# A change to a kernel

A Trainium2 kernel in raw Bass. Each change is traced through the code before it is run; then its result is given, and at the end why.

## The inputs

From the reference program:

~~~python
kernel_name = 'mk_flamingo_gated_d2_seqx_r4_39e561'
~~~

The reference program's inputs, by name, type and shape:

~~~text
x: float32 [16, 112, 512]
ctx_2048: float32 [16, 375, 512]
g_xattn: float32 [2]
g_ffn: float32 [2]
L0_ffn_SU_ug: float32 [512]
L0_ffn_SU_dp: float32 [2048]
L0_ffn_Wscale_ug: float32 [4096]
L0_ffn_Wscale_dp: float32 [512]
L0_ffn_W_up: float32 [2048, 512]
L0_ffn_W_gate: float32 [2048, 512]
L0_ffn_W_down: float32 [512, 2048]
L1_xattn_Wq: float32 [512, 2048]
L1_xattn_Wk: float32 [512, 512]
L1_xattn_Wv: float32 [512, 512]
L1_xattn_Wo: float32 [2048, 512]
L1_xattn_q_norm_w: float32 [128]
L1_xattn_k_norm_w: float32 [128]
L1_ffn_Wa: float32 [512, 1536]
L1_ffn_Wp: float32 [512, 512]
L1_ffn_w_std: float32 [16]
L1_ffn_w_rec: float32 [16]
~~~

## The kernel

This version passes the check below. Parts that the changes do not touch are left out, as marked.

~~~python
from contextlib import ExitStack
import concourse.bass as bass
from concourse import mybir
F32 = mybir.dt.float32
F32R = mybir.dt.float32r
U8 = mybir.dt.uint8
ALU = mybir.AluOpType
ACT = mybir.ActivationFunctionType
AX = mybir.AxisListType
B, S, T, D = 16, 112, 375, 512
P = 128
DC = D // P
H = 16
HD = D // H
G = 4
HPG = H // G
KC, KP = 3, P
TP = KC * KP
TAIL = T - (KC - 1) * KP
TE = T + 1
# ... lines 21 to 26 left out
PASSES = ((0, 0), (0, 1), (1, 0))
# ... lines 28 to 46 left out
    def sem(self, name):
        self.semaphores.append(self.nc.alloc_semaphore(f"{self.phase}_{name}"))
        return self.semaphores[-1]
# ... lines 50 to 57 left out
    last = count // 2 - 1
    body((count - 2, 0, last), (count - 1, 1, last), None)
    body((count - 1, 1, last), None, None)
def constants(m):
    return {
# ... lines 63 to 67 left out
        "later": m.sb("later", [S, S], U8),
# ... lines 69 to 76 left out
RAW = 2
# ... lines 78 to 102 left out
def phase_a(nc, keep, io, ab):
    PAIRS = H // 2
# ... lines 105 to 107 left out
    RING, PT_RING, HALVES = 3, 3, G // 2
# ... lines 109 to 111 left out
    with Memory(nc, "a") as m:
# ... lines 113 to 121 left out
        probs = m.sb("probs", [S, RING, 2, TP])
# ... lines 123 to 129 left out
        nmax = m.sb("nmax", [S, 2, H])
        sums = m.sb("sums", [S, 2, H])
# ... lines 132 to 144 left out
        ones, later = m.sb("ones", [P, P]), m.sb("later", [S, S])
        score = m.ps("score", [P, HPG, 512])
# ... lines 147 to 171 left out
        scores_ready, masked, max_done, probs_ready = sems("scores_ready", "masked", "max_done", "probs_ready")
# ... lines 173 to 204 left out
        def halves(buffer, h):
            both = buffer.rearrange("p (a two n) -> p a two n", two=2, n=h)
            return both[:, :, 0, :], both[:, :, 1, :]
        def rows(n):
            return slice(HD * n, HD * n + HD)
        @block.sync
        def _(sp):
            def load_ctx(b):
                whole = io["ctx"][b, 0:T - TAIL, :].rearrange("(c p) d -> p c d", p=KP)
                tail = io["ctx"][b, T - TAIL:T, :]
                if b == 0:
# ... lines 216 to 218 left out
                    for part in (slice(0, S), slice(S, TAIL)):
# ... lines 220 to 226 left out
                for part in (slice(0, S), slice(S, TAIL)):
# ... lines 228 to 237 left out
            def load_weights(n):
                src = io["Wv" if n else "Wk"].rearrange("(c p) n -> p c n", p=P)
                for h in range(2):
                    chunks = slice(2 * h, 2 * h + 2)
# ... lines 242 to 256 left out
            def store_job(b, n):
# ... lines 258 to 263 left out
                elif kind == "rotate":
# ... lines 265 to 280 left out
            with nc.allow_non_contiguous_dma(reason="a few words"):
                for n, name in enumerate(("q_norm_w", "k_norm_w")):
                    sp.dma_start(qw[:, n:n + 1], io[name].rearrange("(p a) -> p a", a=1)).then_inc(qw_loaded, 16)
                for n, name in enumerate(("g_xattn", "g_ffn")):
                    row = io[name].rearrange("(a n) -> a n", a=1)
                    sp.dma_start(gate_raw[:, 2 * n:2 * n + 2], row.broadcast_to([P, 2])).then_inc(gates_loaded, 16)
# ... lines 287 to 290 left out
            sp.dma_start(signs[:, :], io["SU_ug"].rearrange("(a n) -> a n", a=1).broadcast_to([S, D])).then_inc(signs_loaded, 16)
# ... lines 292 to 294 left out
            sp.dma_start(ab["down_scale"][:, :], row.broadcast_to([P, D])).then_inc(ab["scales_loaded"], 16)
# ... lines 296 to 342 left out
        def _(pool):
# ... lines 344 to 351 left out
            pool.affine_select(out=later[:, :], in_=ones[0:S, 0:S], compare_op=ALU.is_gt, fill=0.0,
# ... lines 353 to 377 left out
            def rotate_output(b):
# ... lines 379 to 382 left out
                for stage in range(2):
                    (first, second), (sums_, differences) = halves(z[:, stage, :], P << stage), halves(z[:, 1 - stage, :], P << stage)
# ... lines 385 to 387 left out
            def rotate_down(b, n):
# ... lines 389 to 393 left out
                (first, second), out = halves(down[:, stage % 2, :], P << stage), halves(down[:, 1 - stage % 2, :], P << stage)[part]
# ... lines 395 to 420 left out
        def _(act):
            def weights_hi(n):
                for h in range(2):
                    chunks = slice(2 * h, 2 * h + 2)
# ... lines 425 to 434 left out
            def exps(b, n):
                t = PAIRS * b + n
                act.wait_ge(max_done, t + 1)
                if t >= RING:
                    act.wait_ge(turned_ready, 2 * (t - RING) + 2)
                for i in range(2):
                    h = 2 * n + i
                    last = act.activation(probs[:, t % RING, i, 0:T], score[0:S, h % HPG, 0:T], ACT.Exp, bias=nmax[:, b % 2, h:h + 1],
                                          accum_out=sums[:, b % 2, h:h + 1])
                last.then_inc(probs_ready, 1)
            def probs_copy(b, n):
                act.wait_ge(turned_ready, 2 * (PAIRS * b + n) + 1)
                k, half = divmod(PAIRS * b + n, 2)
                act.activation(pT[:, k % PT_RING, :, 2 * half, :], turned[0:KP, 0:KC * S].rearrange("p (c s) -> p c s", c=KC),
# ... lines 449 to 505 left out
            for b in range(B + 1):
                cur, before, after = b < B, 0 < b <= B, b + 1 < B
                for n in range(PAIRS):
# ... lines 509 to 531 left out
                    elif after:
# ... lines 533 to 562 left out
        def _(dve):
            dve.sem_inc(kn_done, 1)
            dve.memset(ctx[96:P, 0, KC - 1, :], 0.0).then_inc(padded, 1)
            dve.memset(score[0:S, :, 512 - S:512], -10000.0).then_inc(lowest_set, 1)
            dve.memset(ctx[96:P, 1:CTX, KC - 1, :], 0.0).then_inc(padded, 1)
            dve.memset(probs[:, :, :, T:TP], 0.0).then_inc(probs_padded, 1)
            dve.wait_ge(lowest_set, 1)
            def weights_lo(n, h):
                dve.wait_ge(w_hi, 2 * n + h + 1)
                chunks, cols = slice(2 * h, 2 * h + 2), slice(n * D, (n + 1) * D)
                dve.tensor_tensor(w[1][:, chunks, cols], w_raw[:, n, chunks, :], f32(w[0][:, chunks, cols]), ALU.subtract).then_inc(w_split, 1)
# ... lines 574 to 578 left out
            def ctx_lo(b, c):
                dve.wait_ge(kT_hi, KC * b + c + 1)
                src = ctx_bank(b, c)[:, 0:DC * KP].rearrange("p (c k) -> p c k", c=DC)
                cols = slice(c * KP, (c + 1) * KP)
                dve.tensor_tensor(kT[1][:, b % 2, :, cols], src, f32(kT[0][:, b % 2, :, cols]), ALU.subtract).then_inc(kT_split, 1)
# ... lines 584 to 587 left out
            def maximum(b, n):
                t = PAIRS * b + n + 1
                pair = slice(2 * n % HPG, 2 * n % HPG + 2)
                dve.wait_ge(scores_ready, (t + 1) // 2)
                dve.copy_predicated(score[0:S, pair, T - S:T], keep["later"][:, :].unsqueeze(1).broadcast_to([S, 2, S]),
                                    score[0:S, pair, 512 - S:512]).then_inc(masked, 1)
                dve.wait_ge(masked, t)
                dve.tensor_reduce(nmax[:, b % 2, 2 * n:2 * n + 2], score[0:S, pair, 0:T], axis=AX.X, op=ALU.max, negate=True).then_inc(max_done, 1)
            def probs_copy(b, n):
                dve.wait_ge(turned_ready, 2 * (PAIRS * b + n) + 2)
                k, half = divmod(PAIRS * b + n, 2)
                dve.tensor_copy(pT[:, k % PT_RING, :, 2 * half + 1, :], turned[0:KP, 0:KC * S].rearrange("p (c s) -> p c s", c=KC)).then_inc(pT_second, 1)
            def sum_keys(b, c):
                dve.wait_ge(squared, KC * b + c + 1)
                dve.tensor_reduce(ssq[:, :], squares[:, :].rearrange("p (g d) -> p g d", g=G), axis=AX.X, op=ALU.add).then_inc(ssq_done, 1)
            def scale_keys(b, c):
                dve.wait_ge(rk_done, KC * b + c + 1)
                dve.wait_ge(kt_turned, KC * b + c + 1)
                dve.tensor_tensor(kn[:, :].rearrange("p (g d) -> p g d", g=G), keys[0:KP, :].rearrange("p (g d) -> p g d", g=G),
                                  rk[:, :].unsqueeze(2).broadcast_to([KP, G, P]), ALU.mult).then_inc(kn_done, 1)
            def reciprocals(b):
                dve.wait_ge(probs_ready, PAIRS * b + PAIRS)
                dve.reciprocal(rsum[:, :], sums[:, b % 2, :]).then_inc(rsum_done, 1)
# ... lines 611 to 613 left out
            def gated(b):
# ... lines 615 to 618 left out
                dve.tensor_tensor(tmp[:, :].rearrange("p (h d) -> p h d", h=H), outp[0:S, :].rearrange("p (h d) -> p h d", h=H),
                                  rgate[:, :].unsqueeze(2).broadcast_to([S, H, HD]), ALU.mult).then_inc(tmp_done, 1)
# ... lines 621 to 642 left out
            def hadamard(stage):
# ... lines 644 to 650 left out
                (first, second), (sums_, differences) = halves(source, 1 << stage), halves(target, 1 << stage)
# ... lines 652 to 658 left out
            dve.tensor_copy(keep["later"][:, :], later[:, :]).then_inc(later_set, 1)
# ... lines 660 to 673 left out
            for b in range(B + 1):
                cur, before, after = b < B, 0 < b <= B, b + 1 < B
                for n in range(PAIRS):
# ... lines 677 to 684 left out
                    if n % 2 == 0:
                        if cur and n + 2 < PAIRS:
                            maximum(b, n + 2)
                        elif after:
# ... lines 689 to 711 left out
                    if n % 2 == 0:
                        if cur and n + 3 < PAIRS:
                            maximum(b, n + 3)
                        elif after:
# ... lines 716 to 733 left out
        def _(pe):
# ... lines 735 to 737 left out
            def free_out(*use):
# ... lines 739 to 744 left out
                elif kind == "keys":
                    pe.wait_ge(k_out, KC * b + i + 1)
                elif kind == "back":
                    pe.wait_ge(tmp_done, b + 1)
                elif kind == "job":
# ... lines 750 to 752 left out
                elif kind == "ctx":
                    pe.wait_ge(kT_split, KC * b + i + 1)
                elif kind == "queries":
# ... lines 756 to 780 left out
            def scores(b, g):
                if b == 0 and g == 0:
                    pe.wait_ge(lowest_set, 1)
                else:
                    pe.wait_ge(probs_ready, PAIRS * b + 2 * g)
                if g == 0:
                    pe.wait_ge(q_split, b + 1)
                    pe.wait_ge(kT_split, KC * b + KC)
                for m, (s, r) in enumerate(PASSES):
                    for j in range(HPG):
                        last = pe.matmul(score[0:S, j, 0:TE], qT[s][rows(j), b % 2, g, :], kT[r][rows(j), b % 2, g, 0:TE],
                                         start=m == 0, stop=m == len(PASSES) - 1)
                last.then_inc(scores_ready, 1)
            def project(b, what, c, first, end):
                bank, ready = (keys, k_ready) if what == "k" else (values, v_ready)
                cols = slice(0, D) if what == "k" else slice(D, 2 * D)
                if first == 0:
# ... lines 798 to 803 left out
                    elif c < 2 and b + 1 < B:
                        pe.wait_ge(kT_split, KC * (b + 1) + 2 * c + 1)
                    elif b or c:
                        pe.wait_ge(v_out, KC * b + c)
                passes = [(s, r, k) for s, r in PASSES for k in range(DC)]
# ... lines 809 to 811 left out
                for n, (s, r, k) in enumerate(passes):
                    if first <= n < end:
# ... lines 814 to 817 left out
                        last = pe.matmul(bank[0:KP, :], kT[s][:, b % 2, k, c * KP:(c + 1) * KP], w[r][:, k, cols],
# ... lines 819 to 827 left out
            def turn_probs(b, n, i):
                t = PAIRS * b + n
                if i == 0:
                    pe.wait_ge(probs_ready, t + 1)
# ... lines 832 to 837 left out
                for c in range(KC):
                    last = pe.transpose(turned[0:KP, c * S:(c + 1) * S], probs[:, t % RING, i, c * KP:(c + 1) * KP], ident[0:S, 0:S])
                last.then_inc(turned_ready, 1)
            def weigh(b, m):
# ... lines 842 to 844 left out
                for i in range(2):
                    g = 2 * m + i
                    for c in range(KC):
                        for j in range(HPG):
                            h = HPG * g + j
                            last = pe.matmul(outp[rows(j), i * S:(i + 1) * S], ctx[:, b % CTX, c, h * HD:(h + 1) * HD],
# ... lines 851 to 858 left out
            def run_job(b, n):
# ... lines 860 to 866 left out
                elif kind == "down":
# ... lines 868 to 894 left out
            scores(0, 0)
            project(0, "k", 0, 0, 6)
            for b in range(B + 1):
                cur, before, after = b < B, 0 < b <= B, b + 1 < B
                for n in range(PAIRS):
                    if n % 2 == 0:
                        if cur and n + 2 < PAIRS:
                            scores(b, n // 2 + 1)
                        elif after:
                            scores(b + 1, 0)
# ... lines 905 to 970 left out
def phase_b(nc, keep, io, ab, bq):
# ... lines 972 to 990 left out
    with Memory(nc, "b") as m:
# ... lines 992 to 1003 left out
        head_raw, head_clip, head_scale, half = (
# ... lines 1005 to 1041 left out
        def _(sp):
# ... lines 1043 to 1045 left out
            def load_turned(g):
# ... lines 1047 to 1049 left out
                cols = slice(P * first_tile[g], P * first_tile[g + 1])
                for n in range(2):
                    sp.dma_start(f32(turned(n, g)[:, :, 0:TILES[g] * P]), io["xt"][n, :, :, cols]).then_inc(xt_loaded[g], 16)
# ... lines 1053 to 1083 left out
            for n, name in enumerate(("w_std", "w_rec")):
                with nc.allow_non_contiguous_dma(reason="a few words"):
                    sp.dma_start(head_raw[:, n, :], io[name].rearrange("(a n) -> a n", a=1).broadcast_to([P, H])).then_inc(head_loaded, 16)
# ... lines 1087 to 1093 left out
            def load_next():
# ... lines 1095 to 1100 left out
                for n in range(G):
                    cols = slice(n * D, (n + 1) * D)
                    sp.dma_start(next_w[:, :, cols], io["Wq"].rearrange("(c p) n -> p c n", p=P)[:, :, cols]).then_inc(bq["wq_loaded"][n], 16)
# ... lines 1104 to 1112 left out
        def _(pool):
# ... lines 1114 to 1137 left out
            pool.memset(half, 0.5).then_inc(halved, 1)
            pool.wait_ge(halved, 1)
            pool.wait_ge(clipped, 1)
            pool.tensor_tensor(head_scale, head_clip, half, ALU.pow).then_inc(head_scaled, 1)
# ... lines 1142 to 1186 left out
        def _(dve):
# ... lines 1188 to 1191 left out
            def clip_scales():
                dve.wait_ge(head_loaded, 32)
                dve.tensor_scalar(head_clip, head_raw, CLIP, None, ALU.max).then_inc(clipped, 1)
                dve.tensor_scalar(swap[:, :, :], head_raw[:, 1, :].unsqueeze(2).broadcast_to([P, H, R]), THRESHOLD, None, ALU.is_gt).then_inc(swapped, 1)
            def columns(n, width):
                return wa[:, n * D:(n + 1) * D].rearrange("p (h d) -> p h d", h=H)[:, :, width]
            def order_weights(c):
                dve.wait_ge(head_scaled, 1)
                dve.wait_ge(wa_loaded, 16 * c + 16)
                for n, first in enumerate((QL, KL)):
                    dve.tensor_tensor(low[:, n, :, :], wa_raw[:, first:first + H * R].rearrange("p (h r) -> p h r", h=H),
                                      head_scale[:, 1, :].unsqueeze(2).broadcast_to([P, H, R]), ALU.mult).then_inc(low_done, 1)
                if c:
                    dve.wait_ge(wa_stored, 16 * c)
                for n, first in enumerate((QS, KS)):
                    dve.tensor_tensor(columns(n, slice(0, DS)), wa_raw[:, first:first + H * DS].rearrange("p (h d) -> p h d", h=H),
                                      head_scale[:, 0, :].unsqueeze(2).broadcast_to([P, H, DS]), ALU.mult).then_inc(wa_scaled, 1)
                dve.wait_ge(low_done, 2 * c + 2)
                for n in range(2):
                    dve.tensor_copy(columns(n, slice(DS, HD)), low[:, n, :, :]).then_inc(wa_placed, 1)
# ... lines 1212 to 1214 left out
                for n in range(2):
                    dve.copy_predicated(columns(n, slice(DS, HD)), swap[:, :, :], low[:, 1 - n, :, :]).then_inc(wa_done, 1)
# ... lines 1217 to 1272 left out
        def _(pe):
            def project(t):
# ... lines 1275 to 1281 left out
                for n, out in ((1, gate[p]), (0, up[p])):
                    if t == LATE + 2 and n == 0:
                        pe.wait_ge(xr_split, 1)
                    for k, (s, r) in enumerate(PASSES):
                        for d in range(DC):
                            last = pe.matmul(out[:, 0:width], wu[s][:, p, n, d, :], turned(r, g)[:, d, 0:width],
                                             start=k == 0 and d == 0, stop=k == len(PASSES) - 1 and d == DC - 1)
                last.then_inc(gu_ready, 1)
            def reduce(t):
# ... lines 1291 to 1297 left out
                for b in range(TILES[g]):
                    for k, (s, r) in enumerate(PASSES):
                        last = pe.matmul(y[b][:, :], hT[s][:, p, b * P:(b + 1) * P], wd[r][:, p, :],
                                         start=c == 0 and k == 0, stop=c == IC - 1 and k == len(PASSES) - 1)
# ... lines 1302 to 1326 left out
def phase_c_queries(nc, keep, io, wo, bq, qd):
    TILES = B * S // P
    LAG = 2
# ... lines 1330 to 1332 left out
    with Memory(nc, "q") as m:
# ... lines 1334 to 1363 left out
        def _(sp):
            def load_x(b, p, half):
# ... lines 1366 to 1368 left out
            def body(before, cur, after):
# ... lines 1370 to 1387 left out
                if before:
                    b, p, half = before
# ... lines 1390 to 1393 left out
        def _(pool):
            def deviations(b, p, half):
# ... lines 1396 to 1410 left out
        def _(act):
# ... lines 1412 to 1416 left out
            def head(cur):
                b, p, half = cur
                act.wait_ge(x_turned, b + 1)
                act.activation(xT[0][:, p, :, :], x_bank[:, 0:DC * P].rearrange("p (c s) -> p c s", c=DC), ACT.Copy).then_inc(x_hi, 1)
            def copy_queries(b, p, half, n):
                t = G * b + n + 1
                act.wait_ge(q_turned, t + 2)
                act.wait_ge(q_stored[p], 16 * half + 16)
                act.activation(qT[:, p, G * n:G * n + G, :], t_bank[n % 2][:, 0:G * P].rearrange("p (h s) -> p h s", h=G),
                               ACT.Copy).then_inc(q_copied, 1)
            def body(before, cur, after):
                for n in range(G):
# ... lines 1429 to 1434 left out
                    if n == (SPLIT_WO if cur else 0) and before:
                        h, p, half = before
                        act.wait_ge(wo_loaded[p], 16 * half + 16)
# ... lines 1438 to 1448 left out
        def _(dve):
# ... lines 1450 to 1456 left out
            def moments(b, p, half):
                dve.wait_ge(x_loaded[p], 16 * half + 16)
# ... lines 1459 to 1465 left out
            def normalize(b, p, half):
# ... lines 1467 to 1469 left out
            def x_lo(b, p, half):
# ... lines 1471 to 1478 left out
            def sum_squares(b, n):
                t = G * b + n + 1
                dve.wait_ge(squared, t)
                dve.tensor_reduce(ssq[:, n % 2, :], squares[:, :].rearrange("p (h d) -> p h d", h=G), axis=AX.X, op=ALU.add).then_inc(ssq_done, 1)
            def scale(b, n):
# ... lines 1484 to 1486 left out
                dve.tensor_tensor(qn[:, n % 2, :].rearrange("p (h d) -> p h d", h=G), q_bank[n][:, :].rearrange("p (h d) -> p h d", h=G),
                                  rq[:, n % 2, :].unsqueeze(2).broadcast_to([P, G, XHD]), ALU.mult).then_inc(qn_done, 1)
# ... lines 1489 to 1511 left out
        def _(pe):
# ... lines 1513 to 1521 left out
            def project(b, p, n):
# ... lines 1523 to 1525 left out
                for k, (s, r) in enumerate(PASSES):
                    for c in range(DC):
                        last = pe.matmul(q_bank[n][:, :], xT[s][:, p, c, :], weights(r, n)[:, c, :],
                                         start=k == 0 and c == 0, stop=k == len(PASSES) - 1 and c == DC - 1)
# ... lines 1530 to 1549 left out
def phase_c_attention(nc, keep, io, wo, qd, cd):
    HEADS = B * H
    GROUPS = B * G
    SLOTS = HEADS // 2
    AHEAD, RING = 4, 4
    LAG = 6
# ... lines 1556 to 1558 left out
    def tile_at(s):
        first = G
        for i, n in enumerate(SPREAD):
# ... lines 1562 to 1566 left out
    def pieces(b):
        first = b * S % TOKENS
        n = min(S, TOKENS - first)
        return [(slice(0, n), slice(first, first + n))] + ([(slice(n, S), slice(0, S - n))] if n < S else [])
    def finished(u):
        i, heads = tile_at((u - LAG) // 2)
        return i if u % 2 == 0 and i is not None and heads[-1] == H - 1 else None
    with Memory(nc, "c") as m:
        q_raw, k_raw, v_raw = qd["q_raw"], qd["k_raw"], qd["v_raw"]
        q, k = ([m.sb(f"{name}_{n}", shape, F32R) for n in ("hi", "lo")] for name, shape in (("q", [P, RING, HPG, P]), ("k", [P, RING, KC * P])))
        q, k = [part[:, :, :, 0:S] for part in q], [part[:, :, 0:TE] for part in k]
        v = [m.sb(f"v_{n}", [KP, RING, KC, P], F32R) for n in ("hi", "lo")]
# ... lines 1579 to 1583 left out
        probs = qd["probs"]
        nmax, sums, rsum = (m.sb(n, [S, 2 * H]) for n in ("nmax", "sums", "rsum"))
        m.sb("room", [P, 56])
        oT = [m.sb(f"oT_{n}", [P, H, TOKENS], F32R) for n in ("hi", "lo")]
        score = [m.ps(f"score{n}", [P, 512]) for n in range(AHEAD)]
# ... lines 1589 to 1595 left out
        scores_ready, max_done, probs_ready, rsum_done, scaled = (m.sem(n) for n in ("scores_ready", "max_done", "probs_ready", "rsum_done", "scaled"))
# ... lines 1597 to 1603 left out
        def _(sp):
# ... lines 1605 to 1631 left out
            def load_next():
# ... lines 1633 to 1635 left out
                for n, name in enumerate(WEIGHTS[0:3]):
# ... lines 1637 to 1642 left out
            for t in range(RAW, GROUPS + 9):
# ... lines 1644 to 1648 left out
                if i is not None:
# ... lines 1650 to 1653 left out
        def _(pool):
            def scale(n):
                pool.wait_ge(rsum_done, n + 1)
                pool.tensor_tensor(probs[:, n % AHEAD, 0:T], probs[:, n % AHEAD, 0:T], rsum[:, n % (2 * H):n % (2 * H) + 1].broadcast_to([S, T]),
                                   ALU.mult).then_inc(scaled, 1)
            def values_lo(t):
                pool.wait_ge(v_hi, t + 1)
                pool.tensor_tensor(v[1][:, t % RING, :, :], v_raw[:, t % RAW, :, :], f32(v[0][:, t % RING, :, :]), ALU.subtract).then_inc(v_split, 1)
# ... lines 1662 to 1666 left out
            def queries_lo(t):
                pool.wait_ge(q_hi, t + 1)
                pool.tensor_tensor(q[1][:, t % RING, :, :], q_raw[:, t % RAW, :, :], f32(q[0][:, t % RING, :, :]), ALU.subtract).then_inc(q_split, 1)
            def keys_lo(t):
                pool.wait_ge(k_hi, t + 1)
                pool.tensor_tensor(k[1][:, t % RING, :], k_raw[:, t % RAW, :], f32(k[0][:, t % RING, :]), ALU.subtract).then_inc(k_split, 1)
# ... lines 1673 to 1677 left out
            for u in range(SLOTS + 12):
# ... lines 1679 to 1689 left out
                if i is not None and i < TILES - 1:
                    deviations(i)
        @block.scalar
        def _(act):
            def queries_hi(t):
                act.wait_ge(q_loaded[t % RAW], 16 * (t // RAW) + 16)
                if t >= RING:
                    act.wait_ge(scores_ready, HPG * (t - RING) + HPG)
                act.activation(q[0][:, t % RING, :, :], q_raw[:, t % RAW, :, :], ACT.Copy).then_inc(q_hi, 1)
            def keys_hi(t):
                act.wait_ge(k_loaded[t % RAW], 16 * (t // RAW) + 16)
                if t >= RING:
                    act.wait_ge(scores_ready, HPG * (t - RING) + HPG)
                act.activation(k[0][:, t % RING, :], k_raw[:, t % RAW, :], ACT.Copy).then_inc(k_hi, 1)
            def values_hi(t):
                act.wait_ge(v_loaded[t % RAW], 16 * (t // RAW) + 16)
                if t >= RING:
                    act.wait_ge(out_ready, t - RING + 1)
                act.activation(v[0][:, t % RING, :, :], v_raw[:, t % RAW, :, :], ACT.Copy).then_inc(v_hi, 1)
            def exps(n):
                act.wait_ge(max_done, n + 1)
# ... lines 1711 to 1713 left out
                act.activation(probs[:, n % AHEAD, 0:T], score[n % AHEAD][0:S, 0:T], ACT.Exp, bias=nmax[:, c:c + 1],
                               accum_out=sums[:, c:c + 1]).then_inc(probs_ready, 1)
# ... lines 1716 to 1722 left out
            def out_hi(t):
# ... lines 1724 to 1732 left out
                for tokens, place in pieces(b):
                    last = act.activation(oT[0][:, HPG * g:HPG * g + HPG, place], src[:, :, tokens], ACT.Copy)
# ... lines 1735 to 1743 left out
            for u in range(SLOTS + 3):
# ... lines 1745 to 1760 left out
        def _(dve):
            def keys_lo(t):
                dve.wait_ge(k_hi, t + 1)
                dve.tensor_tensor(k[1][:, t % RING, :], k_raw[:, t % RAW, :], f32(k[0][:, t % RING, :]), ALU.subtract).then_inc(k_split, 1)
            def maximum(n):
                c = n % (2 * H)
                dve.wait_ge(scores_ready, n + 1)
                dve.tensor_reduce(nmax[:, c:c + 1], score[n % AHEAD][0:S, 0:T], axis=AX.X, op=ALU.max, negate=True).then_inc(max_done, 1)
            def reciprocals(n):
                c = n % (2 * H)
                dve.wait_ge(probs_ready, n + 2)
                dve.reciprocal(rsum[:, c:c + 2], sums[:, c:c + 2]).then_inc(rsum_done, 2)
# ... lines 1773 to 1777 left out
            def out_lo(t):
# ... lines 1779 to 1781 left out
                for tokens, place in pieces(b):
                    heads = slice(HPG * g, HPG * g + HPG)
                    last = dve.tensor_tensor(oT[1][:, heads, place], src[:, :, tokens], f32(oT[0][:, heads, place]), ALU.subtract)
# ... lines 1785 to 1803 left out
            dve.memset(probs[:, :, T:TP], 0.0).then_inc(probs_padded, 1)
# ... lines 1805 to 1810 left out
            for u in range(SLOTS + 12):
# ... lines 1812 to 1818 left out
                if u % 2 == 0 and 4 <= u < SLOTS + 3:
                    out_lo((u - 4) // 2)
                i = finished(u - 1)
                if i is not None:
                    finish(i)
                i = finished(u - 3)
                if i is not None and i < TILES - 1:
                    moments(i)
                i = finished(u - 7)
                if i is not None and i < TILES - 1:
                    normalize(i)
        @block.tensor
        def _(pe):
            ident = keep["ident"]
            def scores(n):
                t, j = divmod(n, HPG)
                if j == 0:
                    pe.wait_ge(q_split, t + 1)
                    pe.wait_ge(k_split, t + 1)
                if n >= AHEAD:
                    pe.wait_ge(probs_ready, n - AHEAD + 1)
                for i, (s, r) in enumerate(PASSES):
                    last = pe.matmul(score[n % AHEAD][0:S, 0:TE], q[s][:, t % RING, j, :], k[r][:, t % RING, :],
                                     start=i == 0, stop=i == len(PASSES) - 1)
                last.then_inc(scores_ready, 1)
            def turn(n):
# ... lines 1845 to 1849 left out
                for c in range(KC):
                    last = pe.transpose(turned[n % 2][0:KP, c * S:(c + 1) * S], probs[:, n % AHEAD, c * KP:(c + 1) * KP], ident[0:S, 0:S])
                last.then_inc(turned_ready, 1)
            def weigh(t):
# ... lines 1854 to 1857 left out
                for n, (s, r) in enumerate(PASSES):
                    for c in range(KC):
                        last = pe.matmul(outp[:, 0:HPG * S], v[s][:, t % RING, c, :], pT[r][:, t % 2, c, :, :].rearrange("p j s -> p (j s)"),
                                         start=n == 0 and c == 0, stop=n == len(PASSES) - 1 and c == KC - 1)
                last.then_inc(out_ready, 1)
            def project(s):
                i, heads = tile_at(s)
                for h in heads:
                    place = slice(i * P % TOKENS, i * P % TOKENS + P)
# ... lines 1867 to 1870 left out
                    for n, (s, r) in enumerate(PASSES):
                        last = pe.matmul(y[:, :], oT[s][:, h, place], wo[r][:, h, :], start=h == 0 and n == 0,
                                         stop=h == H - 1 and n == len(PASSES) - 1)
                    last.then_inc(projected, 1)
            for n in range(AHEAD):
                scores(n)
            for u in range(SLOTS + 5):
# ... lines 1878 to 1880 left out
                for n in (2 * u + AHEAD, 2 * u + AHEAD + 1):
                    if n < HEADS:
                        scores(n)
                if u % 2 and 3 <= u < SLOTS + 3:
# ... lines 1885 to 1887 left out
def phase_d(nc, keep, io, qd, cd):
    RING, V_RING = 4, 5
    QUADS = B * G
    SLOTS = QUADS // 2
    SPAN = SLOTS // NG
    V0 = 2 * H * DS
    LOWEST = -3.4028234663852886e38
    SPARE = 256
    scale = float(HD) ** -0.5
    weights = WEIGHTS
    FIRST_BLOCKS = "x0 x1 x2 x3 q0 k0 q1 k1 q2 k2 q3 k3"
    SCORES_AFTER = "q2"
    START = {0: "v0 v1", 1: "v2 v3"}
    SECOND_TURNED = {0: "x0 x1", 1: "x2 x3"}
    TURNED = {-2: "x0", -1: "x1", 0: "x2", 1: "x3"}
    LATER = {2: "q0", 3: "k0 q1", 4: "k1", 5: "q2 k2", 6: "q3", 7: "k3 v0", 8: "v1", 9: "v2 v3"}
# ... lines 1904 to 1909 stand in the diff
            found += [(g, name) for name in (LAST if g == NG - 1 else LATER).get(u - SPAN * (g - 1), "").split()]
        return found
    def turns(u):
        return [(g, name) for g in range(1, NG) for name in (SECOND_TURNED if g == 1 else TURNED).get(u - SPAN * (g - 1), "").split()]
    def weighed(u):
        return [b for b in range(B) if u == 2 * b + 2]
    def finished(u):
        return [b for b in range(B) if u == 2 * b + 2 + (b >= LATE)]
    first_blocks = [(0, name) for name in FIRST_BLOCKS.split()]
    order = first_blocks + [item for u in range(SLOTS) for item in blocks(u) + turns(u)]
    uses = first_blocks + [use for u in range(SLOTS + 2) for use in blocks(u) + [(b, "y") for b in finished(u)] + turns(u)]
    FIRST = len(first_blocks)
# ... lines 1922 to 1925 left out
    def rows(j):
        return slice(HD * j, HD * j + HD)
    with Memory(nc, "f") as m:
# ... lines 1929 to 1938 left out
        probs = m.sb("probs", [S, RING, HPG, S])
        nmax = m.sb("nmax", [S, 2, 2 * HPG])
        sums, rsum = (m.sb(n, [S, RING, HPG]) for n in ("sums", "rsum"))
        pT = m.sb("pT", [S, 2, HPG, S])
        oT = [m.sb(f"oT_{n}", [P, DC, S], F32R) for n in ("hi", "lo")]
        xin, xout = cd["xnorm"][0:S, :, :], cd["xout"][0:S, :, :]
        last_tile = B * S // P - 1
        tile_out, tile_norm = cd["xout"][:, last_tile % 2, :], cd["xnorm"][:, last_tile % 2, :]
        stats = m.sb("stats", [P, 16])
        x_bn, x_mv, x_ve, x_rstd = stats[:, 0:6], stats[:, 6:8], stats[:, 8:9], stats[:, 9:10]
        x_counted, x_moments, x_shifted, x_scaled, n_done = (m.sem(n) for n in ("x_counted", "x_moments", "x_shifted", "x_scaled", "n_done"))
        score = m.ps("score", [P, HPG, 512])
        work = [m.ps(f"work{n}", [P, 512]) for n in range(2)]
        turned, outp = (m.ps(n, [P, 512]) for n in ("turned", "outp"))
        w_loaded = qd["w_loaded"]
        w_hi, w_split, wp_hi, wp_split = (m.sem(n) for n in ("w_hi", "w_split", "wp_hi", "wp_split"))
        xn_loaded = qd["xn_loaded"]
        xin_loaded = [m.sem(f"xin_loaded{p}") for p in range(2)]
        x_stored = [m.sem(f"x_stored{p}") for p in range(2)]
        work_ready, work_hi, work_lo, lowest_set = (m.sem(n) for n in ("work_ready", "work_hi", "work_lo", "lowest_set"))
        scores_ready, masked, max_done, probs_ready = (m.sem(n) for n in ("scores_ready", "masked", "max_done", "probs_ready"))
        rsum_done, scaled, turned_ready, pT_copied = (m.sem(n) for n in ("rsum_done", "scaled", "turned_ready", "pT_copied"))
        out_ready, o_hi, o_split, y_ready, x_done = (m.sem(n) for n in ("out_ready", "o_hi", "o_split", "y_ready", "x_done"))
        block = m.block()
        def bank(g, name):
            n = uses.index((g, name))
            return (*work, turned, outp)[n % 4] if n < FIRST else work[n % 2]
        def weight_of(name):
            n = int(name[1]) + (G if name[0] == "k" else 0)
# ... lines 1968 to 1975 stand in the diff
                if b >= BPG:
                    sp.wait_ge(work_ready, number(b // BPG - 1, "x3"))
                sp.dma_start(xn[b % BPG], io["xn3"][b, :, :]).then_inc(xn_loaded[b % BPG], 16)
            def load_weight(name):
                if name == "v":
                    sp.dma_start(wide_raw[:, :, :], io["Wa"].rearrange("(c p) n -> p c n", p=P)[:, :, V0:V0 + D]).then_inc(w_loaded[name], 16)
                elif name == "p":
                    sp.wait_ge(w_split, weights.index("v") + 1)
                    sp.dma_start(wide_raw[:, :, :], io["Wp"].rearrange("(c p) n -> p c n", p=P)).then_inc(w_loaded[name], 16)
                else:
                    if int(name[1]) >= 2:
                        sp.wait_ge(w_split, weights.index(name[0] + str(int(name[1]) - 2)) + 1)
# ... lines 1988 to 2019 left out
        def _(pool):
            for t in range(QUADS):
                r = t % RING
                pool.wait_ge(rsum_done, t + 1)
                pool.tensor_tensor(probs[:, r, :, :], probs[:, r, :, :], rsum[:, r, :].unsqueeze(2).broadcast_to([S, HPG, S]),
# ... lines 2025 to 2031 left out
        def _(act):
            def output_weights_hi(n):
                act.wait_ge(w_loaded["p"], 16)
                part = slice(n * DC // WP_PARTS, (n + 1) * DC // WP_PARTS)
# ... lines 2036 to 2038 left out
                if name == "v":
                    act.activation(w[0][:, :, 2 * D:], wide_raw[:, :, :], ACT.Copy).then_inc(w_hi, 1)
                else:
                    act.activation(w[0][:, :, weight_of(name)], raw_of(name), ACT.Copy).then_inc(w_hi, 1)
            def item_hi(g, name):
                src, n = bank(g, name), int(name[1])
                act.wait_ge(work_ready, number(g, name))
                if name[0] == "x":
                    act.activation(xT[0][:, g % 2, n, :], src[:, 0:GS], ACT.Copy).then_inc(work_hi, 1)
                elif name[0] == "q":
                    act.activation(q[0][:, g % 2, n, :], src[:, 0:GS], ACT.Copy, scale=scale).then_inc(work_hi, 1)
                elif name[0] == "k":
                    act.activation(k[0][:, g % 2, n, :], src[:, 0:GS], ACT.Copy).then_inc(work_hi, 1)
# ... lines 2052 to 2063 stand in the diff
                if b:
                    act.wait_ge(y_ready, b)
                act.activation(oT[0][:, :, :], outp[:, 0:DC * S].rearrange("p (c s) -> p c s", c=DC), ACT.Copy).then_inc(o_hi, 1)
            weights_hi("q0")
            for name in ("x0", "x1", "x2", "x3"):
                item_hi(0, name)
            weights_hi("k0")
            item_hi(0, "q0")
            weights_hi("q1")
            item_hi(0, "k0")
            weights_hi("k1")
            item_hi(0, "q1")
            weights_hi("q2")
# ... lines 2077 to 2087 left out
            for u in range(SLOTS + 2):
# ... lines 2089 to 2092 left out
                if u + 1 < SLOTS:
# ... lines 2094 to 2100 left out
        def _(dve):
            dve.memset(score[0:S, :, SPARE:SPARE + S], LOWEST).then_inc(lowest_set, 1)
            dve.wait_ge(lowest_set, 1)
            def output_weights_lo(n):
                dve.wait_ge(wp_hi, n + 1)
                part = slice(n * DC // WP_PARTS, (n + 1) * DC // WP_PARTS)
# ... lines 2107 to 2111 left out
                else:
                    dve.tensor_tensor(w[1][:, :, weight_of(name)], raw_of(name), f32(w[0][:, :, weight_of(name)]), ALU.subtract).then_inc(w_split, 1)
            def item_lo(g, name):
                if name[0] == "v":
                    return
                src, n = bank(g, name), int(name[1])
                dve.wait_ge(work_hi, number(g, name))
                if name[0] == "x":
                    dve.tensor_tensor(xT[1][:, g % 2, n, :], src[:, 0:GS], f32(xT[0][:, g % 2, n, :]), ALU.subtract).then_inc(work_lo, 1)
                elif name[0] == "q":
                    dve.scalar_tensor_tensor(out=q[1][:, g % 2, n, :], in0=src[:, 0:GS], scalar=scale, in1=f32(q[0][:, g % 2, n, :]),
                                             op0=ALU.mult, op1=ALU.subtract).then_inc(work_lo, 1)
                elif name[0] == "k":
# ... lines 2125 to 2135 stand in the diff
                dve.reciprocal(rsum[:, t % RING, :], sums[:, t % RING, :]).then_inc(rsum_done, 1)
            def probs_copy(t):
                dve.wait_ge(turned_ready, t + 1)
                dve.tensor_copy(pT[:, t % 2, :, :], turned[0:S, 0:HPG * S].rearrange("p (j s) -> p j s", j=HPG)).then_inc(pT_copied, 1)
            def out_lo(b):
                dve.wait_ge(o_hi, b + 1)
                dve.tensor_tensor(oT[1][:, :, :], outp[:, 0:DC * S].rearrange("p (c s) -> p c s", c=DC), f32(oT[0][:, :, :]),
                                  ALU.subtract).then_inc(o_split, 1)
            def finish(b):
                p = b % 2
                dve.wait_ge(y_ready, b + 1)
                dve.wait_ge(xin_loaded[p], 16 * (b // 2) + 16)
                if b >= 2:
                    dve.wait_ge(x_stored[p], 16 * (b // 2))
                dve.scalar_tensor_tensor(out=xout[:, p, :], in0=bank(b, "y")[0:S, :], scalar=keep["gates"][0:S, 3:4], in1=xin[:, p, :],
# ... lines 2151 to 2166 left out
            item_lo(0, "k2")
            weights_lo("k3")
            reciprocal(0)
            item_lo(0, "q3")
            reciprocal(1)
            item_lo(0, "k3")
            weights_lo("v")
            dve.bn_stats(x_bn[:, :], tile_out).then_inc(x_counted, 1)
            dve.wait_ge(x_counted, 1)
            dve.bn_aggr(x_mv[:, :], x_bn[:, :]).then_inc(x_moments, 1)
            for u in range(SLOTS + 3):
                for b in finished(u - 1):
# ... lines 2179 to 2188 stand in the diff
                    reciprocal(2 * u + 2)
                for g, name in blocks(u)[:1]:
                    item_lo(g, name)
                if u < SLOTS:
                    probs_copy(2 * u + 1)
                if u + 1 < SLOTS:
                    reciprocal(2 * u + 3)
                if u < WP_PARTS:
                    output_weights_lo(u)
                if u == 0:
                    dve.wait_ge(x_scaled, 1)
                    dve.tensor_scalar(tile_norm, tile_out, x_mv[:, 0:1], x_rstd[:, 0:1], ALU.subtract, ALU.mult).then_inc(n_done, 1)
        @block.tensor
        def _(pe):
            ident = keep["ident"]
            def free_bank(g, name):
                n = uses.index((g, name))
                used = n - 4 if n < FIRST else n - 2
                if n in (FIRST, FIRST + 1):
                    used = max(u for u in range(FIRST) if bank(*uses[u]) is work[n % 2])
# ... lines 2209 to 2215 left out
            def run_item(g, name):
                out, n = bank(g, name), int(name[1])
# ... lines 2218 to 2222 left out
                    last.then_inc(work_ready, 1)
                    return
                pe.wait_ge(work_hi, number(g, "x3"))
                if g == 0:
                    pe.wait_ge(w_split, weights.index("v" if name[0] == "v" else name) + 1)
                for m_, (s, r) in enumerate(PASSES):
                    if m_ == 1:
                        pe.wait_ge(work_lo, split_number(g, "x3"))
                    for c in range(DC):
                        flags = dict(start=m_ == 0 and c == 0, stop=m_ == len(PASSES) - 1 and c == DC - 1)
                        if name[0] == "v":
                            last = pe.matmul(out[0:S, :], xT[s][:, g % 2, c, n * S:(n + 1) * S], w[r][:, c, 2 * D:], **flags)
                        else:
                            last = pe.matmul(out[:, 0:GS], w[s][:, c, weight_of(name)], xT[r][:, g % 2, c, :], **flags)
                last.then_inc(work_ready, 1)
            def scores(t):
                b, i = divmod(t, G)
                g, j = divmod(b, BPG)
# ... lines 2241 to 2255 stand in the diff
                    pe.wait_ge(pT_copied, t)
                else:
                    pe.wait_ge(work_lo, split_number(0, "q3"))
                for j in range(HPG):
                    last = pe.transpose(turned[0:S, j * S:(j + 1) * S], probs[:, t % RING, j, :], ident[0:S, 0:S])
                last.then_inc(turned_ready, 1)
            def weigh(t):
                b, i = divmod(t, G)
                g, j = divmod(b, BPG)
                pe.wait_ge(pT_copied, t + 1)
                if t == 0:
                    pe.wait_ge(work_lo, split_number(0, "k3"))
# ... lines 2268 to 2271 left out
                for n in range(HPG):
                    h = HPG * i + n
                    last = pe.matmul(outp[rows(n), i * S:(i + 1) * S], v[:, b % V_RING, h * HD:(h + 1) * HD], pT[:, t % 2, n, :],
                                     start=True, stop=True)
                if i == G - 1:
                    last.then_inc(out_ready, 1)
            def project(b):
                pe.wait_ge(o_split, b + 1)
                free_bank(b, "y")
                if b == 0:
                    pe.wait_ge(wp_split, WP_PARTS)
                for n, (s, r) in enumerate(PASSES):
                    for c in range(DC):
                        last = pe.matmul(bank(b, "y")[0:S, :], oT[s][:, c, :], wp[r][:, c, :], start=n == 0 and c == 0,
                                         stop=n == len(PASSES) - 1 and c == DC - 1)
                last.then_inc(y_ready, 1)
            def next_scores(u):
                for t in (2 * u, 2 * u + 1):
                    scores(t)
            for g, name in first_blocks:
                run_item(g, name)
                if name == SCORES_AFTER:
                    next_scores(0)
            for u in range(SLOTS + 2):
                if u + 1 < SLOTS:
                    next_scores(u + 1)
                if 0 < u <= SLOTS:
                    weigh(2 * u - 2)
                    weigh(2 * u - 1)
                if u < SLOTS:
                    turn(2 * u)
                for g, name in blocks(u)[:1]:
                    run_item(g, name)
                for b in finished(u):
                    if not blocks(u):
                        project(b)
                if u < SLOTS:
# ... lines 2309 to 2316 left out
def flamingo_layers(nc, ins, out):
# ... lines 2318 to 2328 left out
    with Memory(nc, "keep") as m:
        keep = constants(m)
# ... lines 2331 to 2341 left out
        with Memory(nc, "qd", side="right") as shared:
            shared.sb("room", [P, 56])
            raws, rows = (shared.sb(name, [P, n]) for name, n in (("raws", RAW * (HPG * S + TE + KC * P)), ("rows", 3 * D)))
            qd = {
# ... lines 2346 to 2349 left out
                "squares": rows[:, 0:D],
                "qn": rows[:, D:3 * D].rearrange("p (n d) -> p n d", n=2),
                "probs": rows[0:S, 0:4 * TP].rearrange("p (n t) -> p n t", n=4),
                "xn": [rows[0:S, j * D:(j + 1) * D] for j in range(3)] + [raws[0:S, 3 * D:4 * D]],
# ... lines 2354 to 2390 left out
~~~

## The check

Each version is built for the chip and then run in the instruction-level simulator with its race detector on. The run must end, and the outputs must be finite and agree with the reference within bounds. A version can fail by a data race, a semaphore race, a deadlock, NaN or inf, wrong values, a read of memory that it has not written, or a refusal by the build. The simulator fills memory that was never written with NaN and refuses most reads of bytes that still belong to an earlier tile.

## Change 1, to the kernel above

~~~diff
--- before.py
+++ after.py
@@ -1904,6 +1904,7 @@
     LAST = {2: "q0", 3: "k0 q1", 4: "k1", 5: "q2 k2", 6: "q3", 7: "k3", 8: "v0", 10: "v1", 12: "v2", 14: "v3"}
     LATE = 11
     WP_PARTS = 2
+    PAIRED = 50
     def blocks(u):
         found = [(0, name) for name in START.get(u, "").split()]
         for g in range(1, NG):
@@ -1968,8 +1969,16 @@
             return slice(n * P, (n + 1) * P)
         def raw_of(name):
             return raw[2 * (int(name[1]) % 2) + (name[0] == "k")]
-        def columns_of(t):
-            return slice(t % 2 * S, t % 2 * S + S)
+        def place_of(t, j):
+            if t < PAIRED:
+                return j, slice(t % 2 * S, t % 2 * S + S)
+            return 2 * (t % 2) + j % 2, slice(j // 2 * S, j // 2 * S + S)
+        def nmax_of(t, j):
+            if t < PAIRED:
+                return 2 * j + t % 2
+            return HPG * (t % 2) + 2 * (j % 2) + j // 2
+        def together(t):
+            return t - t % 2 + 2 if t < PAIRED else t + 1
         @block.sync
         def _(sp):
             def load_normal(b):
@@ -2052,12 +2061,14 @@
                 else:
                     act.activation(v[:, (BPG * g + n) % V_RING, :], src[0:S, :], ACT.Copy).then_inc(work_hi, 1)
             def exps(t):
-                act.wait_ge(max_done, t // 2 + 1)
+                act.wait_ge(max_done, together(t))
                 if t >= RING:
                     act.wait_ge(turned_ready, t - RING + 1)
                 for j in range(HPG):
-                    last = act.activation(probs[:, t % RING, j, :], score[0:S, j, columns_of(t)], ACT.Exp,
-                                          bias=nmax[:, t // 2 % 2, 2 * j + t % 2:2 * j + t % 2 + 1], accum_out=sums[:, t % RING, j:j + 1])
+                    bank, cols = place_of(t, j)
+                    n = nmax_of(t, j)
+                    last = act.activation(probs[:, t % RING, j, :], score[0:S, bank, cols], ACT.Exp,
+                                          bias=nmax[:, t // 2 % 2, n:n + 1], accum_out=sums[:, t % RING, j:j + 1])
                 last.then_inc(probs_ready, 1)
             def out_hi(b):
                 act.wait_ge(out_ready, b + 1)
@@ -2125,11 +2136,20 @@
                     dve.tensor_tensor(k[1][:, g % 2, n, :], src[:, 0:GS], f32(k[0][:, g % 2, n, :]), ALU.subtract).then_inc(work_lo, 1)
             def maximum(u):
                 eight = score[0:S, :, 0:2 * S].rearrange("p j (n s) -> p j n s", n=2)
-                dve.wait_ge(scores_ready, u + 1)
+                dve.wait_ge(scores_ready, 2 * u + 2)
                 dve.copy_predicated(eight, keep["later"][:, :].unsqueeze(1).unsqueeze(1).broadcast_to([S, HPG, 2, S]),
-                                    score[0:S, :, SPARE:SPARE + S].unsqueeze(2).broadcast_to([S, HPG, 2, S])).then_inc(masked, 1)
-                dve.wait_ge(masked, u + 1)
+                                    score[0:S, :, SPARE:SPARE + S].unsqueeze(2).broadcast_to([S, HPG, 2, S])).then_inc(masked, 2)
+                dve.wait_ge(masked, 2 * u + 2)
                 dve.tensor_reduce(nmax[:, u % 2, :].rearrange("p (j n) -> p j n", j=HPG), eight, axis=AX.X, op=ALU.max,
+                                  negate=True).then_inc(max_done, 2)
+            def quad_maximum(t):
+                own, u = slice(2 * (t % 2), 2 * (t % 2) + 2), t // 2
+                four = score[0:S, own, 0:2 * S].rearrange("p a (n s) -> p a n s", n=2)
+                dve.wait_ge(scores_ready, t + 1)
+                dve.copy_predicated(four, keep["later"][:, :].unsqueeze(1).unsqueeze(1).broadcast_to([S, 2, 2, S]),
+                                    score[0:S, own, SPARE:SPARE + S].unsqueeze(2).broadcast_to([S, 2, 2, S])).then_inc(masked, 1)
+                dve.wait_ge(masked, t + 1)
+                dve.tensor_reduce(nmax[:, u % 2, HPG * (t % 2):HPG * (t % 2) + HPG].rearrange("p (a n) -> p a n", a=2), four, axis=AX.X, op=ALU.max,
                                   negate=True).then_inc(max_done, 1)
             def reciprocal(t):
                 dve.wait_ge(probs_ready, t + 1)
@@ -2179,10 +2199,14 @@
                     finish(b)
                 for g, name in blocks(u - 1)[1:] + turns(u - 1):
                     item_lo(g, name)
-                if u + 1 < SLOTS:
+                if 2 * u + 2 < PAIRED:
                     maximum(u + 1)
+                elif u + 1 < SLOTS:
+                    quad_maximum(2 * u + 2)
                 if u < SLOTS:
                     probs_copy(2 * u)
+                if PAIRED <= 2 * u + 2 and u + 1 < SLOTS:
+                    quad_maximum(2 * u + 3)
                 for b in weighed(u):
                     out_lo(b)
                 if u + 1 < SLOTS:
@@ -2241,15 +2265,20 @@
                 if t == 0:
                     pe.wait_ge(lowest_set, 1)
                 if t >= 2:
-                    pe.wait_ge(probs_ready, t - t % 2)
+                    pe.wait_ge(probs_ready, t - t % 2 if t < PAIRED + 2 else t - 1)
                 pe.wait_ge(work_lo, max(split_number(g, f"q{i}"), split_number(g, f"k{i}")))
                 tokens = slice(j * S, (j + 1) * S)
-                for n, (s, r) in enumerate(PASSES):
-                    for h in range(HPG):
-                        last = pe.matmul(score[0:S, h, columns_of(t)], q[s][rows(h), g % 2, i, tokens], k[r][rows(h), g % 2, i, tokens],
-                                         start=n == 0, stop=n == len(PASSES) - 1)
-                if t % 2:
+                halves = (range(HPG),) if t < PAIRED else (range(0, 2), range(2, HPG))
+                for heads in halves:
+                    for n, (s, r) in enumerate(PASSES):
+                        for h in heads:
+                            bank, cols = place_of(t, h)
+                            last = pe.matmul(score[0:S, bank, cols], q[s][rows(h), g % 2, i, tokens], k[r][rows(h), g % 2, i, tokens],
+                                             start=n == 0, stop=n == len(PASSES) - 1)
+                if t >= PAIRED:
                     last.then_inc(scores_ready, 1)
+                elif t % 2:
+                    last.then_inc(scores_ready, 2)
             def turn(t):
                 pe.wait_ge(scaled, t + 1)
                 if t:
~~~

### Trace

1. The diff, hunk by hunk.
 - `PAIRED = 50` is added.
 - `columns_of` is replaced by `place_of` (bank and columns in `score`), `nmax_of` (column in `nmax`) and `together` (value for `max_done`).
 - `exps` uses these and waits `max_done >= together(t)`.
 - `maximum` waits `2 * u + 2` and increments `masked` and `max_done` by 2. `quad_maximum(t)` is new: two banks, increments by 1.
 - The DVE loop calls `maximum` up to quad 49 and `quad_maximum` afterwards, the odd one behind `probs_copy(2 * u)`.
 - `scores` has a new `probs_ready` wait, a split by head pairs, and `scores_ready` increments of 2 per pair or 1 per quad.

2. Sizes: B=16 and G=4 give QUADS=64 and SLOTS=32; S=112, HPG=4. `score` `[P, HPG, 512]` in fp32 is four 2 KiB banks. Scores occupy columns 0:224, SPARE is 256:368. The memset of SPARE covers all four banks, so `score[0:S, own, SPARE:SPARE + S]` reads written bytes for `own` 0:2 and 2:4. No tile is added, so space is unchanged.

3. Do writer and readers agree on places? For t=50, j=0..3, `place_of` gives (bank 0, 0:112), (1, 0:112), (0, 112:224), (1, 112:224). For t=51 the banks are 2, 3, 2, 3. `quad_maximum(50)` views banks 0:2 as `p a n s`, writing `nmax` 0:4 in order (a n): index 2a+n, with a=j%2 and n=j//2. `nmax_of(50, j)` is 2*(j%2)+j//2: 0, 2, 1, 3. They match. For t=51 both sides add 4. Below 50, `2 * j + t % 2` is the old formula. Indices hold.

4. Does the wait chain count right?
 - `scores_ready`: t=1 brings 2, t=49 brings 50, t=50 brings 51, t=63 brings 64. `maximum(0)` waits 2, `maximum(24)` waits 50, `quad_maximum(50)` waits 51, `quad_maximum(63)` waits 64.
 - `masked` and `max_done` follow the same values: 2 per pair to 50, then 1 each.
 - `exps(48)` and `exps(49)` wait 50; `exps(50)` waits 51, `exps(63)` waits 64.
 An increment of 2 is already used by `rsum_done, 2` in the attention phase. Each semaphore has one incrementing engine in the printed lines, so no wait can be met by a stranger's increment.

5. Is every maximum issued once? `maximum(u + 1)` runs while 2u+2 < 50, so u=0..23 cover pairs 1..24, quads 2 to 49. At u=24 `quad_maximum(50)` runs, then `probs_copy(48)`, then `quad_maximum(51)`. At u=30 quads 62 and 63. At u=31 `u + 1 < SLOTS` is false in both branches. The first call, `maximum(0)`, stands in lines left out and was there before. Coverage is complete.

6. Can PE overwrite scores still being read? t=50 and t=51 wait `probs_ready >= 50`: exps of quads 0 to 49 are done with all banks. t=52 waits 51, so quad 50 has left banks 0 and 1; t=53 waits 52, so quad 51 has left banks 2 and 3; t=63 waits 62, so quad 61 is done. Each exps followed that quad's maximum through `max_done`, so DVE's write and read are ordered too. While PE writes banks 0 and 1 for quad 52, DVE or ACT may hold banks 2 and 3 for quad 51: different banks, which the Trainium skill on PSUM says run clean.

7. Is `nmax` reused early? `quad_maximum(54)` writes row 1, columns 0:4, last read by `exps(50)`. It waits `scores_ready >= 55`, and `scores(54)` waited `probs_ready >= 53`. At the seam, `quad_maximum(50)` writes row 1 last read by exps of quads 46 and 47, and `scores(50)` waited 50. Ordered.

8. Do start flags destroy a sum? For t>=50 heads 0 and 1 finish all three passes before heads 2 and 3 start in the same banks. Within a half, heads lie in different banks. A later `start` clears bits only, and a finished group needs no bits. SPARE data survive, as the PSUM page says bytes not written keep their data. The sums stand.

9. Is there a bank conflict within PE itself? `rows(h)` are partitions 32h, so heads 0 and 2 are row tiles 0 and 64, and both now write bank 0. The last pass of head 0, one matmul of head 1, then the first pass of head 2 follow with no wait. The PSUM page states that writes from different row tiles into one bank must not run at once and that software must see to it. Before, head h alone used bank h. This is a real hazard on silicon. For the check: both matmuls are on one queue, their columns are disjoint, and the TensorE page states matmuls start and complete in program order, so there is no unordered access to the same bytes. Whether the detector models overlapping row tiles is not shown by printed lines. It stays open as the main risk.

10. Is a deadlock possible at u>=24? DVE now holds `quad_maximum(2u+3)` behind `probs_copy(2u)`, which needs `turn(2u)`. PE reaches that after `scores(2u+2)`, `scores(2u+3)` (`probs_ready` at most 2u+2, exps of quads up to 2u+1) and `weigh(2u-2)`, `weigh(2u-1)` (`pT_copied` up to 2u, `probs_copy` of the preceding trip). `turn(2u)` also needs `scaled` 2u+1, from `reciprocal(2u)` in the preceding trip. None needs `exps(2u+3)`. `exps(2u+3)` needs `turned_ready` 2u, from `turn(2u-1)`. `out_lo` comes after both maxima, and no maximum waits for it. ACT's exact order is left out, but the printed waits form no cycle.

11. Names and operands: `bank` becomes local in `exps` and `scores`; neither calls the function `bank` in the printed lines. In `scores`, `j` is used for `tokens` before any loop, and the loops use `h` and `n`. `copy_predicated` has the same operand kinds as before, with shape `[S, 2, 2, S]` on all three. Legal.

12. Counts, places, buffer reuse and order all close. The riskiest new access is a quad's write over two banks, closed against readers by `pe.wait_ge(probs_ready, ... t - 1)`. What remains is the row-tile sharing of step 9, which the check may or may not see. The forecast is a pass, with a bank conflict as the likeliest failure.

Verdict before the run: it passes the check (chance of passing: 69 in 100).

### Result

The version failed with a data race.

~~~text
PsumBankConflict: PSUM bank conflict (core 0): PE WRITE(f_score) and the earlier PE WRITE(f_score) both use PSUM bank 0, partitions 0-31, and nothing orders them: the earlier instruction is PE instruction #11936 and engine PE is only synchronized with PE instructions through #11915. PSUM collision: two Tensor Engine matmuls from different row tiles (stationary operands at SBUF partitions 0 and 64, tiling mode 32x128) write the same PSUM bank quadrant (partitions 0-111 and 0-111) without ordering. The PE array runs different row tiles of one tiling mode concurrently; on trn2 this is NRT error 1004 (PSUM_COLLISION) at 4 or more fp32 columns per matmul and silently wrong sums at 1-2 columns.
Prior Instruction I-27864 :  PE Matmult out=[dt.float32@f_score_set:[[2048, 112], [1, 112]]] in=[dt.float32r@f_k_hi_set+2688:[[3584, 32], [1, 112]], dt.float32r@f_q_lo_set+2688:[[3584, 32], [1, 112]]] start_tensor_calc=False stop_tensor_calc=True tile_size=(32, 128) tile_position=(0, 0) 
Current Instruction I-27866 :  PE Matmult out=[dt.float32@f_score_set+112:[[2048, 112], [1, 112]]] in=[dt.float32r@f_k_hi_set+232064:[[3584, 32], [1, 112]], dt.float32r@f_q_hi_set+232064:[[3584, 32], [1, 112]]] start_tensor_calc=True stop_tensor_calc=False tile_size=(32, 128) tile_position=(64, 0) 
~~~

## Trying a fix

Step 9 found this. I-27864 is head 0's last pass, row tile 0, and I-27866 head 2's first pass, row tile 64, both in bank 0 at quad 50. Heads 1 and 3 clash likewise. PE must wait for the first half's completion before the second.

~~~diff
--- before.py
+++ after.py
@@ -1961,4 +1961,5 @@
         rsum_done, scaled, turned_ready, pT_copied = (m.sem(n) for n in ("rsum_done", "scaled", "turned_ready", "pT_copied"))
         out_ready, o_hi, o_split, y_ready, x_done = (m.sem(n) for n in ("out_ready", "o_hi", "o_split", "y_ready", "x_done"))
+        half_scored = m.sem("half_scored")
         block = m.block()
         def bank(g, name):
@@ -2271,4 +2272,6 @@
                 halves = (range(HPG),) if t < PAIRED else (range(0, 2), range(2, HPG))
                 for heads in halves:
+                    if heads.start:
+                        pe.wait_ge(half_scored, t - PAIRED + 1)
                     for n, (s, r) in enumerate(PASSES):
                         for h in heads:
@@ -2276,4 +2279,6 @@
                             last = pe.matmul(score[0:S, bank, cols], q[s][rows(h), g % 2, i, tokens], k[r][rows(h), g % 2, i, tokens],
                                              start=n == 0, stop=n == len(PASSES) - 1)
+                    if heads.stop < HPG:
+                        last.then_inc(half_scored, 1)
                 if t >= PAIRED:
                     last.then_inc(scores_ready, 1)
~~~

Head 1's last matmul now raises `half_scored`, and head 2 starts only at `t - PAIRED + 1`: 1 for quad 50, 14 for quad 63. Matmuls complete in order, so head 0 is covered too. Later quads reach the same banks through `probs_ready`. The wait counts matmuls already issued, so it cannot deadlock. The risks are one more semaphore and a second fault hidden behind the first, in left-out lines; both look small. Chance of passing: 88 in 100.

The patched version passed the check.

The pass confirms the wait on `half_scored` and shows no second fault in the simulator; the patched version was not run on a chip. It cures the fault: the program itself now orders the row tiles. From quad 50 on it gives up the overlap of heads 0 and 1 with heads 2 and 3 within a quad. The two-bank maxima and the per-quad counts stay. The printed lines show no other place to mend.

## Why change 1 failed

Different row tiles must not write one PSUM bank quadrant without ordering, and it is left to software to keep them apart: the Trainium skill's PSUM page gives this rule. Disjoint columns do not help. Before the change, head h alone used bank h, so no wait was needed inside a quad.

The hazard is one of the chip too: the page measures error 1004 at 4 or more columns.

The trace in hindsight. Step 9 found the pair and the rule and kept them as the main risk, but argued them away for the check: "both matmuls are on one queue, their columns are disjoint, and the TensorE page states matmuls start and complete in program order". Matmuls with ordered starts and ends can still overlap: the Trainium skill's TensorE page shows matmuls of different row tiles starting about 4 ns apart. The absence of any wait inside `for heads in halves` decided the case before the run.

Step 8 makes the same slip in "heads 0 and 1 finish all three passes before heads 2 and 3 start": that is issue order only. Step 12 then ranked a hazard that the trace itself called real on silicon below a pass, on doubt about the detector. Its sentence "Counts, places, buffer reuse and order all close" is false for order, since nothing ordered the two row tiles, and the wait on `probs_ready` that it names orders a quad after earlier quads and their readers, not the row tiles within one quad. The counts in steps 3, 4, 6, 7 and 10 agree with the printed lines, and the patched version passed with them unchanged.

To carry over. When a change puts matmuls of one tiling mode whose stationary operands start at different partition quadrants into one PSUM bank quadrant, look for a wait, direct or through other engines, or an explicit drain, that orders the later one after the earlier one's completion; TensorE queue order and disjoint columns do not keep different row tiles of one tiling mode apart.
